# A change to a kernel

A Trainium2 kernel in raw Bass. Each change is traced through the code before it is run; then its result is given, and at the end why.

## The inputs

From the reference program:

~~~python
kernel_name = 'mk_conv_seq_d2_conv_nhwc512_r2_5fb94e'
~~~

The reference program's inputs, by name, type and shape:

~~~text
x: float32 [4, 32, 32, 256]
L0_conv_ln_g: float32 [256]
L0_conv_ln_b: float32 [256]
L0_conv_wq: float32 [256, 256]
L0_conv_bq: float32 [256]
L0_conv_wv: float32 [256, 256]
L0_conv_bv: float32 [256]
L0_conv_dw_w: float32 [256, 1, 7, 7]
L0_conv_dw_b: float32 [256]
L0_conv_pw_w: float32 [2, 256, 1, 1]
L0_conv_mq_w: float32 [256, 256]
L0_conv_mq_b: float32 [256]
L0_conv_mk_w: float32 [256, 256]
L0_conv_mk_b: float32 [256]
L0_conv_mv_w: float32 [256, 256]
L0_conv_mv_b: float32 [256]
L0_conv_mo_w: float32 [256, 256]
L0_conv_mo_b: float32 [256]
L0_conv_mlp_w: float32 [256, 256]
L0_conv_mlp_b: float32 [256]
L1_conv_w_theta: float32 [256, 32]
L1_conv_b_theta: float32 [32]
L1_conv_w_phi: float32 [256, 32]
L1_conv_b_phi: float32 [32]
L1_conv_w_g: float32 [256, 128]
L1_conv_b_g: float32 [128]
L1_conv_w_o: float32 [128, 256]
L1_conv_b_o: float32 [256]
L1_conv_sigma: float32 []
~~~

## The kernel

This version passes the check below. Parts that the changes do not touch are left out, as marked.

~~~python
from contextlib import ExitStack
import numpy as np
import concourse.bass as bass
from concourse import mybir
F32 = mybir.dt.float32
F32R = mybir.dt.float32r
I32 = mybir.dt.int32
ALU = mybir.AluOpType
ACT = mybir.ActivationFunctionType
AX = mybir.AxisListType
P = 128
B, H, W, C = 4, 32, 32, 256
HW = H * W
NT = HW // P
CB = C // P
R, KS = 2, 7
HG_, WG_ = H // R, W // R
S_ = HG_ * WG_
NH = 8
HD = C // NH
HQ = P // HD
NHG = NH // HQ
NJ = HW // C
C8, C2 = C // 8, C // 2
EPS = 1e-5
PADW = W + 2 * (KS // 2)
PLANE = 20
# ... lines 28 to 36 stand in the diff
K_YP = K_XP + 1
K_M32 = K_YP + NT
K_N = K_M32 + 32
def shape_constants():
# ... lines 41 to 53 left out
    def __init__(self, sem, per, unit=1):
        self.sem, self.per, self.unit = sem, per, unit
    def at(self, b, n):
        assert 1 <= n <= self.per
        return (b * self.per + n) * self.unit
class Use:
    def __init__(self, tile, filled, drained, earlier):
        self.tile, self.filled, self.drained = tile, filled, drained
        self.empty, self.full, self.done = earlier, earlier + 1, earlier + 1
# ... lines 63 to 69 left out
    def use(self, *key):
        return self.uses[key]
# ... lines 72 to 75 left out
def unit_of(b, s, back):
    at = UNITS * b + s - back
    return divmod(at, UNITS) if 0 <= at < UNITS * B else None
def slots():
    return [(b, s) for b in range(B + 1) for s in range(UNITS)] + [(B + 1, 0)]
# ... lines 81 to 86 left out
        cur, front, post, fin = b < B, n < B, 0 <= m < B, 0 <= mm < B
# ... lines 88 to 115 left out
        for half in range(2):
# ... lines 117 to 128 left out
def build(nc, a, out):
# ... lines 130 to 132 left out
    with ctx:
        def sb(name, shape, dt=F32):
# ... lines 135 to 141 stand in the diff
        w_qh = sb("w_qh", [P, CB, C])
# ... lines 143 to 145 left out
        mlp = sb("mlp", [P, CB, C])
# ... lines 147 to 149 left out
        bq_all = sb("bq_all", [P, 2, C])
# ... lines 151 to 157 stand in the diff
        bq_c, bv_c = cols[:, 0, 0:2], cols[:, 0, 2:4]
        mqb_c, mkb_c = cols[:, 1, 4:6], cols[:, 1, 6:8]
        lng_c, lnb_c, dwb_c = cols[:, 0, 8:10], cols[:, 0, 10:12], cols[:, 2, 12:14]
        pw_c = cols[:, 2, 14:18]
        bth_c, bph_c, bg_c = cols[:, 0, 18:19], cols[:, 0, 19:20], cols[:, 0, 20:21]
        sigma = sb("sigma", [P, 1])
        bqh_c, bkh_c = cols[:, 0, 22:24], cols[:, 0, 24:26]
# ... lines 165 to 170 stand in the diff
        qpad = sb("qpad", [P, 2, PLANE, PADW])
        cstack = sb("cstack", [P, 4, CROWS, PADW])
        gel = sb("gel", [P, CB, S_])
        pos = gel
        samp = gel
        hat_x = sb("hat_x", [P, S_])
        q_parts = sb("q_parts", [P, 2, NHG, HALF], F32R)
        k_parts = cstack[:].rearrange("p k r x -> p (k r x)")[:, 0:2 * NHG * S_].rearrange(
# ... lines 179 to 185 stand in the diff
        mx = sb("mx", [P, 2, 2, HQ])
        mx_t = sb("mx_t", [P, 2, S_], F32R)
# ... lines 188 to 190 left out
        z_all = sb("z_all", [P, 2, 2, NJ, C])
# ... lines 192 to 200 stand in the diff
        ph_st = sb("ph_st", [P, S_], F32R)
# ... lines 202 to 207 left out
        mx1_t = mx_t[96:96 + 4]
        tmp = prob[:].rearrange("p a h m s -> p (a h m s)")
# ... lines 210 to 218 stand in the diff
            "p (q r x) -> p q r x", q=2, r=PLANE)
# ... lines 220 to 228 left out
        dense = ring_of("dense", ps_d, dense_order())
# ... lines 230 to 232 left out
        def signal(name, per, unit=1):
            return Signal(sem(name), per, unit)
        setup_pe = sem("setup_products")
        setup_dve = sem("setup_copies")
        setup_pool = sem("setup_fills")
        minus_rows = sem("minus_rows")
# ... lines 239 to 253 stand in the diff
        hat_done = signal("hat_done", 1)
# ... lines 255 to 258 left out
        max_hi = signal("max_hi", UNITS)
        max_in = [signal(f"max_in{k}", UNITS, 16) for k in range(2)]
        den_log = signal("den_log", UNITS)
# ... lines 262 to 270 stand in the diff
        ph_step = signal("ph_step", 4)
        g_bias = signal("g_bias", 1)
        max1_hi = signal("max1_hi", 1)
        max1_in = signal("max1_in", 2, 16)
        rd1_step = signal("rd1_step", 2)
        out_stored = signal("out_stored", 2, 16)
        class Loads:
            def __init__(self, name):
                self.sem, self.pairs = sem(name), []
            def add(self, dst, src):
                self.pairs.append((dst, src))
            def add_matrix(self, dst, src):
                self.add(dst, src.rearrange("(t p) c -> p t c", p=P))
            def add_to_all_rows(self, dst, src):
                self.add(dst, src.rearrange("(a c) -> a c", a=1).broadcast_to([P, C]))
            def start(self, sp):
                for dst, src in self.pairs:
                    sp.dma_start(dst, src).then_inc(self.sem, 16)
            def wait(self, eng):
# ... lines 290 to 296 stand in the diff
        for n in range(2):
            for_norm.add_to_all_rows(bq_all[:, n, :], a["L0_conv_bq"])
        for at, name in ((0, "bq"), (2, "bv"), (4, "mq_b"), (6, "mk_b"), (8, "ln_g"), (10, "ln_b"), (12, "dw_b")):
# ... lines 300 to 315 left out
        for_fused.add_to_all_rows(mvb_all[:], a["L0_conv_mv_b"])
# ... lines 317 to 323 stand in the diff
        for_rest.add_matrix(w_g[:], a["L1_conv_w_g"])
# ... lines 325 to 329 left out
        def conv_tile(b, cb):
# ... lines 331 to 336 stand in the diff
        block = ctx.enter_context(nc.Block())
        @block.sync
        def _(sp):
# ... lines 340 to 365 left out
            def stack_q(b, half):
# ... lines 367 to 372 left out
                for hg in range(NHG):
                    for row, part in enumerate((0, 1, 0)):
                        sp.dma_start(
                            q_st[32 * row:32 * row + 32, hg * HQ:(hg + 1) * HQ, half * HALF:(half + 1) * HALF].bitcast(F32),
                            q_parts[:, part, hg, :].bitcast(F32)).then_inc(q_in[half].sem, 16)
            def stack_k(b):
                k = dense.use("kh", b)
                sp.wait_ge(k.drained, k.done)
# ... lines 381 to 399 stand in the diff
                    for jp in range(2):
                        k = dense.use("o", b, cb, jp)
                        sp.wait_ge(k.drained, k.done)
                    sp.dma_start(rows[:, cb], z[b % 2][:, cb]).then_inc(out_stored.sem, 16)
            def slot(b, s):
                n, m, mm = b + 1, b - 1, b - 2
# ... lines 406 to 413 stand in the diff
                    stack_q(b, 1)
                if s == 2:
                    if cur:
                        load_z(b)
                    if front:
                        stack_conv(n, 1)
                if s == 5 and front:
                    stack_q(n, 0)
                if s == 6 and front:
# ... lines 423 to 434 stand in the diff
# ... lines 435 to 443 left out
        def _(pe):
# ... lines 445 to 474 left out
            def setup_values():
# ... lines 476 to 482 stand in the diff
            def open_bank(ring, *key):
                k = ring.opening(*key)
                if k.empty:
                    pe.wait_ge(k.drained, k.empty)
                return k.tile
            def close_bank(ins, ring, *key):
                ins.then_inc(ring.use(*key).filled, 1)
            def read_by(ring, *key):
                k = ring.use(*key)
                pe.wait_ge(k.drained, k.done)
            def q_image(b, cb):
# ... lines 494 to 500 stand in the diff
                            ins = pe.matmul(ps[:, jj, :], xln[:, t, cb * P:(cb + 1) * P], wq[:, kt, :],
                                            start=kt == 0, stop=kt == 1)
                    close_bank(ins, dense, "qimg", b, cb, jp)
            def conv(b, cb):
                ps = open_bank(dense, "conv", b, cb)
                pe.wait_ge(conv_in[cb].sem, conv_in[cb].at(b, 4))
                for hi in range(2):
                    for dx in range(KS):
                        for k in range(4):
                            ins = pe.matmul(
                                ps[32 * k:32 * k + 32, 0, :], conv_w[:, cb * 4 + k, hi, dx, :],
                                conv_tile(b, cb)[:, k, 2 * hi:2 * hi + HG_, dx:dx + 2 * WG_ - 1:2],
                                start=hi == 0 and dx == 0, stop=hi == 1 and dx == KS - 1)
# ... lines 514 to 520 stand in the diff
# ... lines 521 to 614 left out
            def mlp_rows(b, cb):
                for jp in range(2):
                    ps = open_bank(dense, "mlp", b, cb, jp)
                    if jp == 0:
                        read_by(dense, "znt", b, cb, 0)
                        read_by(dense, "znt", b, cb, 1)
# ... lines 621 to 628 stand in the diff
                    ps = open_bank(dense, "yt", b, cb, kt)
                    if kt == 0:
                        pe.wait_ge(y_done.sem, y_done.at(b, 2 * cb + 2))
# ... lines 632 to 651 left out
            def max_rows1(b):
                ps = open_bank(dense, "mxt1", b)
                for lh in range(2):
                    read_by(s_ring, "s1", b, lh)
                    ins = pe.transpose(ps[0:4, 0, lh * P:(lh + 1) * P], mx1[:, lh, :], ident)
                close_bank(ins, dense, "mxt1", b)
# ... lines 658 to 672 left out
            def mix1(b):
                ps = open_bank(dense, "den", b)
                for lh in range(2):
# ... lines 676 to 682 stand in the diff
                    for jp in range(2):
# ... lines 684 to 686 left out
                        for jj in range(2):
# ... lines 688 to 694 stand in the diff
                n, m, mm = b + 1, b - 1, b - 2
                cur, front, post, fin = b < B, n < B, 0 <= m < B, 0 <= mm < B
# ... lines 697 to 769 left out
# ... lines 770 to 781 stand in the diff
            sample(0)
# ... lines 783 to 788 stand in the diff
            k = ring.use(*key)
            eng.wait_ge(k.filled, k.full)
            return k.tile
        def drain(ins, ring, *key):
            ins.then_inc(ring.use(*key).drained, 1)
        @block.scalar
        def _(act):
            tables = ["gelu"]
            def with_exp():
# ... lines 798 to 816 stand in the diff
                drain(act.activation(pos[:].rearrange("p a s -> p (a s)"), ps[:].rearrange("p a s -> p (a s)"),
# ... lines 818 to 846 left out
            def max_out(b, u):
                ps = await_bank(act, dense, "mxt", b, u)
                n = UNITS * b + u
# ... lines 850 to 855 stand in the diff
                if pr == 0 and UNITS * b + u >= 2:
                    await_bank(act, v_ring, "v", *divmod(UNITS * b + u - 2, UNITS))
                drain(act.activation(prob[:, u % 2, 2 * pr:2 * pr + 2].rearrange("p h m s -> p (h m) s"), ps_t[:],
# ... lines 859 to 868 left out
            def norm_turned(b, cb):
                for kt in range(CB):
                    ps = await_bank(act, dense, "znt", b, cb, kt)
                    drain(act.activation(zt[:, kt, cb * HALF:(cb + 1) * HALF], ps[:].rearrange("p a s -> p (a s)"),
                                         ACT.Identity, bias=lnb_c[:, kt:kt + 1], scale=lng_c[:, kt:kt + 1]),
                          dense, "znt", b, cb, kt)
# ... lines 875 to 899 stand in the diff
                drain(act.activation(prob1[:, :, lh * HALF:(lh + 1) * HALF],
# ... lines 901 to 907 stand in the diff
                    exps(*unit_of(b, s, 2), 0)
                if unit_of(b, s, 1):
# ... lines 910 to 915 stand in the diff
# ... lines 916 to 918 left out
                if s == 6 and post:
# ... lines 920 to 925 stand in the diff
                    exps(*unit_of(b, s, 2), 1)
                if s == 1 and post:
                    mlp_gelu(m, 0)
# ... lines 929 to 934 stand in the diff
                    conv_gelu(n, 1)
# ... lines 936 to 945 left out
# ... lines 946 to 954 stand in the diff
            query_hi(0, 0)
            offset_tanh(0)
            for_q.wait(act)
            hat_distances(0)
            hat_ramps(0)
# ... lines 960 to 972 stand in the diff
                for_conv.wait(dve)
# ... lines 974 to 994 left out
            def setup_values():
# ... lines 996 to 998 left out
# ... lines 999 to 1031 stand in the diff
                elif b >= 2:
# ... lines 1033 to 1048 left out
            def conv_out(b, cb):
                ps = await_bank(dve, dense, "conv", b, cb)
                drain(dve.tensor_scalar(gel[:, cb, :], ps[:, 0, :], dwb_c[:, cb:cb + 1], None, ALU.add),
                      dense, "conv", b, cb)
# ... lines 1053 to 1085 left out
            def normalise(b, u):
                hg, c0 = unit_at(u)
                dve.wait_ge(rden_done.sem, rden_done.at(b, u + 1))
# ... lines 1089 to 1095 stand in the diff
                    drain(dve.tensor_tensor(part, ps[:], part, ALU.add), dense, "z", b, cb, jp)
                for jp in range(2):
                    k = dense.use("z", b, cb, jp)
# ... lines 1099 to 1124 stand in the diff
                    src.rearrange("p a s -> p (a s)").rearrange("p (y i x k) -> p y x i k", i=2, k=2, x=W // 2),
                    AX.XY, ALU.max)
            def theta_phi(b, lh):
# ... lines 1128 to 1135 stand in the diff
                ps = await_bank(dve, dense, "g", b, lh)
                drain(pooled(ps[:], g_pool[:, lh * P:(lh + 1) * P]), dense, "g", b, lh)
            def phi_parts(b):
# ... lines 1139 to 1141 left out
                bias = bph_c[2 * C8:3 * C8]
# ... lines 1143 to 1183 left out
            def slot(b, s):
                n, m, mm = b + 1, b - 1, b - 2
                cur, front, post, fin = b < B, n < B, 0 <= m < B, 0 <= mm < B
# ... lines 1187 to 1190 left out
                if s == 2 and front:
# ... lines 1192 to 1213 stand in the diff
                    g_rows(m, 1)
# ... lines 1215 to 1220 stand in the diff
                    g_projected(m)
                if cur:
# ... lines 1223 to 1233 stand in the diff
                if s == 6 and post:
                    maxima1(m, 0)
                if s == 6 and front:
# ... lines 1237 to 1266 stand in the diff
# ... lines 1267 to 1271 left out
            for b, s in slots():
# ... lines 1273 to 1307 stand in the diff
            pool.memset(qpad0, 0.0).then_inc(setup_pool, 1)
            pool.memset(ones[:], 1.0).then_inc(setup_pool, 1)
            for_conv.wait(pool)
            for_q.wait(pool)
# ... lines 1312 to 1327 stand in the diff
        'L1_conv_w_theta', 'L1_conv_b_theta', 'L1_conv_w_phi', 'L1_conv_b_phi', 'L1_conv_w_g', 'L1_conv_b_g',
# ... lines 1329 to 1346 left out
~~~

## The check

Each version is built for the chip and then run in the instruction-level simulator with its race detector on. The run must end, and the outputs must be finite and agree with the reference within bounds. A version can fail by a data race, a semaphore race, a deadlock, NaN or inf, wrong values, a read of memory that it has not written, or a refusal by the build. The simulator fills memory that was never written with NaN and refuses most reads of bytes that still belong to an earlier tile. The race detector takes semaphore waits and drains, with what follows from them, as order. Queue order serves between TensorE's matmuls and transposes, except in the row-tile case below; on another engine it does not order a compute instruction's write after an earlier compute instruction's read, whatever the distance. It also counts as data races, when nothing orders them, two engines on one PSUM bank and 32-partition quadrant, reads included; two matmuls from different row tiles of one tiling mode into one bank and quadrant; and two Pool instructions in which different Q7 cores both read or both write the same 16 partitions, the cores being counted from each operand's start partition. A wait on an engine's compute instruction covers its earlier compute instructions. Most reads of SBUF or PSUM bytes last written under another tensor's name are refused, padding included.

## Change 1, to the kernel above

~~~diff
--- before.py
+++ after.py
@@ -28,9 +28,8 @@
 CROWS = HG_ + 2
 UNITS = NHG * NJ
 HALF = HW // 2
-NEWTON = 3
-RSQRT_STEPS = 3 + 3 * NEWTON
 N_ROWS = 21
+BIAS_ROWS = 33
 K_ID = 0
 K_REF = K_ID + P
 K_XP = K_REF + 2 * S_
@@ -135,7 +134,7 @@
             return ctx.enter_context(nc.sbuf_tensor(name, shape, dt))
         def sem(name):
             return ctx.enter_context(nc.semaphore(name))
-        consts = sb("consts", [P, K_N])
+        consts = sb("consts", [P, K_M32])
         ident = consts[:, K_ID:K_ID + P]
         refs = consts[:, K_REF:K_REF + 2 * S_]
         wq = sb("wq", [P, CB, C])
@@ -151,7 +150,6 @@
         lng_all = sb("lng_all", [P, C])
         lnb_all = sb("lnb_all", [P, C])
         mob_all = sb("mob_all", [P, C])
-        mlpb_all = sb("mlpb_all", [P, C])
         bo_all = sb("bo_all", [P, C])
         bvh_all = sb("bvh_all", [P, C])
         cols = sb("cols", [P, 3, 32])
@@ -165,6 +163,9 @@
         pw_all = sb("pw_all", [P, CB, 2, P])
         conv_w = sb("conv_w", [P, 8, 2, KS, 32])
         ones = sb("ones", [P, 32])
+        eps = sb("eps", [P, 1])
+        mlpb_hl = sb("mlpb_hl", [BIAS_ROWS, C], F32R)
+        ones_r = sb("ones_r", [BIAS_ROWS, P], F32R)
         xa = sb("xa", [P, NT, C])
         xln = sb("xln", [P, NT, C])
         hat = sb("hat", [P, NT, S_])
@@ -179,7 +180,7 @@
             "p (a g s) -> p a g s", a=2, g=NHG).bitcast(F32R)
         st1 = sb("st1", [P, NT, 6])
         mv1 = sb("mv1", [P, NT, 2])
-        rs1 = sb("rs1", [P, 4, NT])
+        rs1 = sb("rs1", [P, NT])
         k_st = sb("k_st", [P, 2, HQ, NHG, S_], F32R)
         q_st = sb("q_st", [P, NH, HW], F32R)
         vh = sb("vh", [P, 2, C])
@@ -192,9 +193,9 @@
         z = [z_all[:, k] for k in range(2)]
         zn = sb("zn", [P, NJ, C])
         mid = zn
-        st2 = sb("st2", [P, NT, 6])
+        st2 = st1
         mv2 = sb("mv2", [P, NT, 2])
-        rs2 = sb("rs2", [P, 4, NT])
+        rs2 = sb("rs2", [P, NT])
         zt = sb("zt", [P, CB, HW])
         prob1 = zt
         th_st = sb("th_st", [P, HW], F32R)
@@ -210,9 +211,11 @@
         t_wv, t_mqp, t_mkp, t_mv, t_wqt, t_wvt = [
             tmp[:, n * 512:(n + 1) * 512].rearrange("p (t c) -> p t c", t=2) for n in range(6)]
         t_bv = tmp[:, 3072:3072 + 256].rearrange("p (t c) -> p t c", t=2)
+        m32 = tmp[:, 3328:3328 + 32]
         t_mq = zt[:, 0, 0:512].rearrange("p (t c) -> p t c", t=2)
         t_mk = zt[:, 0, 512:1024].rearrange("p (t c) -> p t c", t=2)
         mvb_all = zt[:, 1, 0:C]
+        mlpb_all = hat_x
         vec_rows = zt[0:N_ROWS, 1, C:C + 3 * P].rearrange("p (n c) -> p n c", n=3)
         dw_g = zt[:, 1, 640:640 + 16 * KS].rearrange("p (k h x) -> p k h x", k=8, h=2)
         qpad0 = att[:].rearrange("p g s -> p (g s)")[:, 0:2 * PLANE * PADW].rearrange(
@@ -239,15 +242,16 @@
         D_ORDERS, D_WQT, D_COLS, D_MKP, D_WVT, D_QUERY, D_ALL = 2, 3, 4, 6, 7, 10, 13
         xa_in = signal("xa_in", 1, 16)
         z_in = signal("z_in", 1, 16)
-        z_biased = signal("z_biased", 2)
+        z_biased = signal("z_biased", 4)
+        bias_rows_done = sem("bias_rows_done")
         ln1_stat = signal("ln1_stat", NT)
         ln1_aggr = signal("ln1_aggr", NT)
-        rsqrt1 = signal("rsqrt1", RSQRT_STEPS + 1)
-        ln1_norm = signal("ln1_norm", NT)
-        ln1_scaled = signal("ln1_scaled", 2)
-        xln_ready = signal("xln_ready", 2)
+        ln1_log = signal("ln1_log", 1)
+        ln1_dev = signal("ln1_dev", 1)
+        ln1_scaled = signal("ln1_scaled", NT)
+        xln_ready = signal("xln_ready", NT)
         conv_in = [signal(f"conv_in{cb}", 4, 16) for cb in range(CB)]
-        conv_done = signal("conv_gelu", CB)
+        conv_done = signal("conv_gelu", 1)
         pos_step = signal("pos_step", 3)
         hat_dist = signal("hat_dist", 1 + NT)
         hat_relu = signal("hat_relu", 2)
@@ -262,9 +266,9 @@
         rden_done = signal("rden_done", UNITS)
         ln2_stat = signal("ln2_stat", NT)
         ln2_aggr = signal("ln2_aggr", NT)
-        rsqrt2 = signal("rsqrt2", 2 * RSQRT_STEPS)
+        ln2_log = signal("ln2_log", 2)
+        ln2_dev = signal("ln2_dev", 2)
         zn_done = signal("zn_done", NT)
-        gelu_done = signal("mlp_gelu", 4)
         y_done = signal("y_done", 4)
         th_hi = signal("th_hi", 2)
         th_lo = signal("th_lo", 2)
@@ -290,7 +294,8 @@
                 eng.wait_ge(self.sem, 16 * len(self.pairs))
         for_q, for_norm, for_conv, for_fused, for_rest = [
             Loads(f"loaded_for_{name}") for name in ("q", "norm", "conv", "fused", "rest")]
-        for_q.add(consts[:], a["shape_constants"])
+        for_q.add(consts[:], a["shape_constants"][:, 0:K_M32])
+        for_q.add(m32, a["shape_constants"][:, K_M32:K_N])
         for_q.add_matrix(wq[:], a["L0_conv_wq"])
         for_norm.add_to_all_rows(lng_all[:], a["L0_conv_ln_g"])
         for_norm.add_to_all_rows(lnb_all[:], a["L0_conv_ln_b"])
@@ -317,7 +322,7 @@
         for_rest.add_matrix(mo[:], a["L0_conv_mo_w"])
         for_rest.add_to_all_rows(mob_all[:], a["L0_conv_mo_b"])
         for_rest.add_matrix(mlp[:], a["L0_conv_mlp_w"])
-        for_rest.add_to_all_rows(mlpb_all[:], a["L0_conv_mlp_b"])
+        for_norm.add_to_all_rows(mlpb_all[:], a["L0_conv_mlp_b"])
         for row in range(3):
             for_rest.add_matrix(w_tp[:, :, row * C8:(row + 1) * C8], a["L1_conv_w_theta"])
         for_rest.add_matrix(w_tp[:, :, 3 * C8:4 * C8], a["L1_conv_w_phi"])
@@ -331,6 +336,8 @@
             return cstack0 if b == 0 and cb else cstack[:]
         def over_rows(row, n):
             return row[:].rearrange("p (a c) -> p a c", a=1).broadcast_to([P, n, C])
+        def by_rows_of(ps):
+            return ps.rearrange("p a s -> p (a s)").rearrange("p (q j) -> p j q", j=NJ)
         def unit_at(u):
             cb, hg, jp = u // 4, (u % 4) // 2, u % 2
             return hg, cb * HALF + jp * S_
@@ -381,19 +388,6 @@
                 for row, part in enumerate((0, 0, 1)):
                     sp.dma_start(k_st[32 * row:32 * row + 32, b % 2].rearrange("p h g s -> p h (g s)").bitcast(F32),
                                  k_parts[:, part].rearrange("p g s -> p (g s)").bitcast(F32)).then_inc(k_in.sem, 16)
-            def max_row(b, u):
-                hg, c0 = unit_at(u)
-                k = dense.use("mxt", b, u)
-                sp.wait_ge(k.drained, k.done)
-                for part in range(2):
-                    sp.dma_start(q_st[96 + part:97 + part, hg * HQ:(hg + 1) * HQ, c0:c0 + S_].bitcast(F32),
-                                 mx_t[32 * part:32 * part + HQ, u % 2, :].bitcast(F32)).then_inc(max_in[u % 2].sem, 16)
-            def max_rows1(b):
-                k = dense.use("mxt1", b)
-                sp.wait_ge(k.drained, k.done)
-                for part in range(2):
-                    sp.dma_start(th_st[96 + part:97 + part, :].bitcast(F32),
-                                 mx1_t[:, part, :].bitcast(F32)).then_inc(max1_in.sem, 16)
             def store(b):
                 rows = out_rows[b].rearrange("(k p j) c -> p k j c", k=2, j=NJ)
                 for cb in range(2):
@@ -406,8 +400,6 @@
                 cur, front, post, fin = b < B, n < B, 0 <= m < B, 0 <= mm < B
                 if s == 1 and front:
                     stack_conv(n, 0)
-                if unit_of(b, s, 1):
-                    max_row(*unit_of(b, s, 1))
                 if s == 0 and fin:
                     store(mm)
                 if s == 1 and cur:
@@ -423,12 +415,10 @@
                     if n + 1 < B:
                         load_a(n + 1)
                     stack_k(n)
-                if s == 7 and post:
-                    max_rows1(m)
             for_q.start(sp)
             load_a(0)
             for_norm.start(sp)
-            sp.wait_ge(setup_pool, 2)
+            sp.wait_ge(setup_pool, 3)
             for_conv.start(sp)
             for_fused.start(sp)
             for_rest.start(sp)
@@ -476,7 +466,7 @@
                 pe.wait_ge(setup_dve, D_WVT)
                 multiply_weights(t_wvt, t_mkp, ps_t[:, 2:4, :])
                 multiply_weights(t_wvt, t_mv, ps_s[:, 0:2, :])
-                pe.wait_ge(setup_pool, 7)
+                pe.wait_ge(setup_pool, 8)
                 for nt in range(2):
                     ins = pe.matmul(ps_s[:, 2, :], t_bv[:, nt, :], t_mv[:, nt, :], start=nt == 0, stop=nt == 1)
                 ins.then_inc(setup_pe, 1)
@@ -494,7 +484,7 @@
                 for jp in range(2):
                     ps = open_bank(dense, "qimg", b, cb, jp)
                     if cb == 0:
-                        pe.wait_ge(xln_ready.sem, xln_ready.at(b, jp + 1))
+                        pe.wait_ge(xln_ready.sem, xln_ready.at(b, (jp + 1) * NJ))
                     for jj in range(2):
                         for kt in range(2):
                             t = 4 * jp + 2 * jj + kt
@@ -514,7 +504,8 @@
                 close_bank(ins, dense, "conv", b, cb)
             def offsets(b):
                 ps = open_bank(dense, "off", b)
-                pe.wait_ge(conv_done.sem, conv_done.at(b, CB))
+                pe.wait_ge(conv_done.sem, conv_done.at(b, 1))
+                read_by(dense, "conv", b, 1)
                 for o in range(2):
                     for kt in range(CB):
                         ins = pe.matmul(ps[:, o, :], pw_all[:, kt, o, :], gel[:, kt, :], start=kt == 0, stop=kt == 1)
@@ -621,8 +612,9 @@
                     for jj in range(2):
                         j = 2 * jp + jj
                         for kt in range(CB):
-                            ins = pe.matmul(ps[:, jj, :], zt[:, kt, cb * HALF + j * P:cb * HALF + (j + 1) * P],
-                                            mlp[:, kt, :], start=kt == 0, stop=kt == 1)
+                            pe.matmul(ps[:, jj, :], zt[:, kt, cb * HALF + j * P:cb * HALF + (j + 1) * P],
+                                      mlp[:, kt, :], start=kt == 0, stop=False)
+                        ins = pe.matmul(ps[:, jj, :], ones_r[:], mlpb_hl[:], start=False, stop=True)
                     close_bank(ins, dense, "mlp", b, cb, jp)
             def turn_output(b, cb):
                 for kt in range(CB):
@@ -676,7 +668,7 @@
                     read_by(t_ring, "t1", b, lh)
                 for mt in range(2):
                     for q in range(4):
-                        rows = prob1[:, mt].rearrange("p (cb q r j) -> p q cb j r", cb=2, q=4, j=NJ)[:, q]
+                        rows = prob1[:, mt].rearrange("p (cb j q r) -> p q cb j r", cb=2, q=4, j=NJ)[:, q]
                         ins = pe.matmul(ps[32 * q:32 * q + 32, 0, :], ones[:], rows, start=mt == 0, stop=mt == 1)
                 close_bank(ins, dense, "den", b)
                 for cb in range(2):
@@ -688,7 +680,7 @@
                             j = 2 * jp + jj
                             for mt in range(2):
                                 ins = pe.matmul(ps[:, jj, :],
-                                                prob1[:, mt, cb * HALF + j:cb * HALF + j + NJ * P - NJ + 1:NJ],
+                                                prob1[:, mt, cb * HALF + j * P:cb * HALF + (j + 1) * P],
                                                 gwo[:, mt, :], start=mt == 0, stop=mt == 1)
                         close_bank(ins, dense, "o", b, cb, jp)
             def slot(b, s):
@@ -770,12 +762,12 @@
             q_image(0, 0)
             q_image(0, 1)
             setup_queries()
-            pe.wait_ge(setup_pool, 6)
+            pe.wait_ge(setup_pool, 7)
             conv(0, 0)
             conv(0, 1)
             pe.wait_ge(setup_dve, D_QUERY)
             queries(0, 0)
-            pe.wait_ge(setup_pool, 8)
+            pe.wait_ge(setup_pool, 9)
             offsets(0)
             setup_values()
             pe.wait_ge(setup_dve, D_ALL)
@@ -783,6 +775,7 @@
             keys(0)
             queries(0, 1)
             pe.wait_ge(minus_rows, 2)
+            pe.wait_ge(bias_rows_done, 6)
             for b, s in slots():
                 slot(b, s)
         def await_bank(eng, ring, *key):
@@ -798,19 +791,29 @@
                 if tables[0] != "exp":
                     act.preload_act_table_set("natural_log_exp_and_others")
                 tables[0] = "exp"
-            def row_norm(b):
-                act.wait_ge(rsqrt1.sem, rsqrt1.at(b, RSQRT_STEPS + 1))
-                if b:
-                    for hg in range(NHG):
-                        await_bank(act, dense, "qh", b - 1, 1, hg)
-                for t in range(NT):
-                    act.activation(xln[:, t, :], xa[:, t, :], ACT.Identity, bias=rs1[:, 0, t:t + 1],
-                                   scale=rs1[:, 1, t:t + 1]).then_inc(ln1_norm.sem, 1)
+            def row_deviation(b):
+                with_exp()
+                act.wait_ge(ln1_aggr.sem, ln1_aggr.at(b, NT))
+                act.activation(rs1[:], mv1[:, :, 1], ACT.Ln, bias=eps[:]).then_inc(ln1_log.sem, 1)
+                act.wait_ge(ln1_log.sem, ln1_log.at(b, 1))
+                act.activation(rs1[:], rs1[:], ACT.Exp, scale=-0.5).then_inc(ln1_dev.sem, 1)
+            def residual_deviation(b, cb):
+                with_exp()
+                rows = slice(cb * NJ, (cb + 1) * NJ)
+                act.wait_ge(ln2_aggr.sem, ln2_aggr.at(b, (cb + 1) * NJ))
+                act.activation(rs2[:, rows], mv2[:, rows, 1], ACT.Ln, bias=eps[:]).then_inc(ln2_log.sem, 1)
+                act.wait_ge(ln2_log.sem, ln2_log.at(b, cb + 1))
+                act.activation(rs2[:, rows], rs2[:, rows], ACT.Exp, scale=-0.5).then_inc(ln2_dev.sem, 1)
             def conv_gelu(b, cb):
                 tables[0] = "gelu"
-                k = dense.use("conv", b, cb)
-                act.wait_ge(k.drained, k.done)
-                act.activation(gel[:, cb, :], gel[:, cb, :], ACT.Gelu).then_inc(conv_done.sem, 1)
+                if cb == 0:
+                    k = dense.use("conv", b, cb)
+                    act.wait_ge(k.drained, k.done)
+                    act.activation(gel[:, cb, :], gel[:, cb, :], ACT.Gelu).then_inc(conv_done.sem, 1)
+                else:
+                    ps = await_bank(act, dense, "conv", b, cb)
+                    drain(act.activation(gel[:, cb, :], ps[:, 0, :], ACT.Gelu, bias=dwb_c[:, cb:cb + 1]),
+                          dense, "conv", b, cb)
             def offset_tanh(b):
                 tables[0] = "gelu"
                 ps = await_bank(act, dense, "off", b)
@@ -850,6 +853,16 @@
                 if n >= 2:
                     act.wait_ge(max_in[n % 2].sem, 32 * (n // 2))
                 act.activation(mx_t[0:HQ, u % 2, :], ps[0:HQ, 0, :], ACT.Copy).then_inc(max_hi.sem, 1)
+                act.wait_ge(max_hi.sem, max_hi.at(b, u + 1))
+                max_row(u, 0)
+            def max_row(u, part):
+                hg, c0 = unit_at(u)
+                act.dma_start(q_st[96 + part:97 + part, hg * HQ:(hg + 1) * HQ, c0:c0 + S_].bitcast(F32),
+                              mx_t[32 * part:32 * part + HQ, u % 2, :].bitcast(F32)).then_inc(max_in[u % 2].sem, 16)
+            def max_rest(b, u):
+                k = dense.use("mxt", b, u)
+                act.wait_ge(k.drained, k.done)
+                max_row(u, 1)
             def exps(b, u, pr):
                 with_exp()
                 await_bank(act, t_ring, "t", b, u, pr)
@@ -875,25 +888,32 @@
             def mlp_gelu(b, cb):
                 tables[0] = "gelu"
                 for jp in range(2):
-                    k = dense.use("mlp", b, cb, jp)
-                    act.wait_ge(k.drained, k.done)
-                    act.activation(mid[:, 2 * jp:2 * jp + 2, :], mid[:, 2 * jp:2 * jp + 2, :],
-                                   ACT.Gelu).then_inc(gelu_done.sem, 1)
+                    ps = await_bank(act, dense, "mlp", b, cb, jp)
+                    drain(act.activation(mid[:, 2 * jp:2 * jp + 2, :], ps[:], ACT.Gelu), dense, "mlp", b, cb, jp)
             def output_turned(b, cb):
                 for kt in range(CB):
                     ps = await_bank(act, dense, "yt", b, cb, kt)
                     drain(act.activation(
-                        zt[:, kt, cb * HALF:(cb + 1) * HALF].rearrange("p (q j) -> p j q", j=NJ),
-                        ps[:].rearrange("p a (c q) -> p (a c) q", c=2), ACT.Copy), dense, "yt", b, cb, kt)
+                        zt[:, kt, cb * HALF:(cb + 1) * HALF].rearrange("p (q j) -> p q j", j=NJ),
+                        ps[:].rearrange("p a (c q) -> p q (a c)", c=2), ACT.Copy), dense, "yt", b, cb, kt)
             def theta_hi(b, lh):
                 ps = await_bank(act, dense, "tp", b, lh)
-                act.activation(th_st[0:3 * C8, lh * HALF:(lh + 1) * HALF], ps[0:3 * C8].rearrange("p a s -> p (a s)"),
-                               ACT.Identity, bias=bth_c[0:3 * C8]).then_inc(th_hi.sem, 1)
+                act.activation(th_st[0:3 * C8, lh * HALF:(lh + 1) * HALF].rearrange("p (j q) -> p j q", j=NJ),
+                               by_rows_of(ps[0:3 * C8]), ACT.Identity, bias=bth_c[0:3 * C8]).then_inc(th_hi.sem, 1)
             def max_out1(b):
                 ps = await_bank(act, dense, "mxt1", b)
                 if b:
                     act.wait_ge(max1_in.sem, max1_in.at(b - 1, 2))
                 act.activation(mx1_t[:, 0, :], ps[0:4, 0, :], ACT.Copy).then_inc(max1_hi.sem, 1)
+                act.wait_ge(max1_hi.sem, max1_hi.at(b, 1))
+                max_row1(0)
+            def max_row1(part):
+                act.dma_start(th_st[96 + part:97 + part, :].bitcast(F32),
+                              mx1_t[:, part, :].bitcast(F32)).then_inc(max1_in.sem, 16)
+            def max_rest1(b):
+                k = dense.use("mxt1", b)
+                act.wait_ge(k.drained, k.done)
+                max_row1(1)
             def exps1(b, lh):
                 with_exp()
                 await_bank(act, t_ring, "t1", b, lh)
@@ -901,7 +921,7 @@
                                      ps_t[:].rearrange("p (m a) s -> p m (a s)", m=2), ACT.Exp), t_ring, "t1", b, lh)
             def slot(b, s):
                 n, m = b + 1, b - 1
-                front, post = n < B, 0 <= m < B
+                cur, front, post = b < B, n < B, 0 <= m < B
                 if s == 5 and front:
                     offset_tanh(n)
                 if unit_of(b, s, 2):
@@ -910,6 +930,8 @@
                     max_out(*unit_of(b, s, 1))
                 if unit_of(b, s, 3):
                     denominators(*unit_of(b, s, 3))
+                if unit_of(b, s, 1):
+                    max_rest(*unit_of(b, s, 1))
                 if s == 0 and post:
                     norm_turned(m, 0)
                 if s == 4 and post:
@@ -920,6 +942,9 @@
                     theta_hi(m, 1)
                 if s == 7 and post:
                     max_out1(m)
+                    max_rest1(m)
+                if s == 7 and n + 1 < B:
+                    row_deviation(n + 1)
                 if s == 7 and front:
                     query_hi(n, 1)
                 if unit_of(b, s, 2):
@@ -929,6 +954,7 @@
                 if s == 2 and post:
                     output_turned(m, 0)
                 if s == 3 and post:
+                    residual_deviation(m, 1)
                     theta_hi(m, 0)
                 if s == 4 and front:
                     conv_gelu(n, 0)
@@ -946,9 +972,10 @@
                 if s == 7 and post:
                     exps1(m, 0)
                     exps1(m, 1)
-                if s == 7 and n + 1 < B:
-                    row_norm(n + 1)
-            row_norm(0)
+                if s == 7 and cur:
+                    residual_deviation(b, 0)
+            act.wait_ge(setup_pool, 1)
+            row_deviation(0)
             conv_gelu(0, 0)
             conv_gelu(0, 1)
             act.wait_ge(setup_dve, D_QUERY)
@@ -960,13 +987,15 @@
             sampled(0)
             key_hi(0)
             query_hi(0, 1)
-            row_norm(1)
+            row_deviation(1)
             for b, s in slots():
                 slot(b, s)
         @block.vector
         def _(dve):
             dve.memset(k_st[96:98].bitcast(F32), -1.0).then_inc(minus_rows, 1)
             dve.memset(ph_st[96:98, :].bitcast(F32), -1.0).then_inc(minus_rows, 1)
+            dve.memset(ones_r[:].bitcast(F32), 1.0).then_inc(bias_rows_done, 1)
+            dve.memset(mlpb_hl[:].bitcast(F32), 0.0).then_inc(bias_rows_done, 1)
             def setup_copy(dst, src):
                 dve.tensor_copy(dst, src).then_inc(setup_dve, 1)
             def setup_orders():
@@ -999,33 +1028,36 @@
                 setup_copy(w_vh[:], ps_s[:, 0:2, :])
                 dve.wait_ge(setup_pe, 8)
                 dve.tensor_tensor(bvh_all[:], ps_s[:, 2, :], mvb_all[:], ALU.add).then_inc(setup_dve, 1)
-            def rsqrt(sig, b, first, var, w):
-                y, t, v = w[:, 1], w[:, 2], w[:, 3]
-                n = [first]
-                def step(ins):
-                    ins.then_inc(sig.sem, 1)
-                    n[0] += 1
-                    dve.wait_ge(sig.sem, sig.at(b, n[0]))
-                step(dve.tensor_scalar(v, var, EPS, None, ALU.add))
-                step(dve.tensor_scalar(t.bitcast(I32), v.bitcast(I32), 1, None, ALU.logical_shift_right))
-                step(dve.tensor_scalar(y.bitcast(I32), t.bitcast(I32), -1.0, float(0x5F3759DF), ALU.mult, ALU.add))
-                for _ in range(NEWTON):
-                    step(dve.tensor_tensor(t, y, y, ALU.mult))
-                    step(dve.scalar_tensor_tensor(t, t, -0.5, v, ALU.mult, ALU.mult))
-                    step(dve.scalar_tensor_tensor(y, t, 1.5, y, ALU.add, ALU.mult))
+            def bias_row_parts():
+                for_norm.wait(dve)
+                dve.wait_ge(bias_rows_done, 2)
+                lo = BIAS_ROWS - 1
+                dve.tensor_copy(mlpb_hl[0:1], mlpb_all[0:1]).then_inc(bias_rows_done, 1)
+                dve.tensor_copy(mlpb_hl[lo:lo + 1], mlpb_all[lo:lo + 1]).then_inc(bias_rows_done, 1)
+                dve.wait_ge(bias_rows_done, 4)
+                dve.tensor_tensor(mlpb_hl[lo:lo + 1], mlpb_all[lo:lo + 1], mlpb_hl[lo:lo + 1].bitcast(F32),
+                                  ALU.subtract).then_inc(bias_rows_done, 1)
             def row_stats(b):
                 dve.wait_ge(xa_in.sem, xa_in.at(b, 1))
-                if b:
-                    dve.wait_ge(ln1_norm.sem, ln1_norm.at(b - 1, NT))
                 for t in range(NT):
                     dve.bn_stats(st1[:, t, :], xa[:, t, :]).then_inc(ln1_stat.sem, 1)
                 dve.wait_ge(ln1_stat.sem, ln1_stat.at(b, NT))
                 for t in range(NT):
                     dve.bn_aggr(mv1[:, t, :], st1[:, t, :]).then_inc(ln1_aggr.sem, 1)
-                dve.wait_ge(ln1_aggr.sem, ln1_aggr.at(b, NT))
-                rsqrt(rsqrt1, b, 0, mv1[:, :, 1], rs1)
-                dve.scalar_tensor_tensor(rs1[:, 0], mv1[:, :, 0], -1.0, rs1[:, 1], ALU.mult,
-                                         ALU.mult).then_inc(rsqrt1.sem, 1)
+            def row_norm(b, tiles):
+                if b and 0 in tiles:
+                    for hg in range(NHG):
+                        await_bank(dve, dense, "qh", b - 1, 1, hg)
+                if 0 in tiles:
+                    dve.wait_ge(ln1_aggr.sem, ln1_aggr.at(b, NT))
+                for t in tiles:
+                    dve.scalar_tensor_tensor(xln[:, t, :], xa[:, t, :], mv1[:, t, 0:1], lng_all[:], ALU.subtract,
+                                             ALU.mult).then_inc(ln1_scaled.sem, 1)
+                dve.wait_ge(ln1_dev.sem, ln1_dev.at(b, 1))
+                for t in tiles:
+                    dve.wait_ge(ln1_scaled.sem, ln1_scaled.at(b, t + 1))
+                    dve.scalar_tensor_tensor(xln[:, t, :], xln[:, t, :], rs1[:, t:t + 1], lnb_all[:], ALU.mult,
+                                             ALU.add).then_inc(xln_ready.sem, 1)
             def q_image(b, cb):
                 if b and cb:
                     dve.wait_ge(conv_in[0].sem, conv_in[0].at(b, 4))
@@ -1089,7 +1121,7 @@
                 drain(dve.tensor_tensor(att[:, hg, c0:c0 + S_], ps_v[:, 0, :], rden[:], ALU.mult), v_ring, "v", b, u)
             def residual(b, cb):
                 if cb == 0:
-                    dve.wait_ge(z_biased.sem, z_biased.at(b, 2))
+                    dve.wait_ge(z_biased.sem, z_biased.at(b, 4))
                 for jp in range(2):
                     ps = await_bank(dve, dense, "z", b, cb, jp)
                     part = z[b % 2][:, cb, 2 * jp:2 * jp + 2, :]
@@ -1099,26 +1131,27 @@
                     dve.wait_ge(k.drained, k.done)
                     for jj in range(2):
                         j = 2 * jp + jj
-                        dve.bn_stats(st2[:, cb * NJ + j, :], z[b % 2][:, cb, j, :]).then_inc(ln2_stat.sem, 1)
+                        dve.bn_stats(st2[:, j, :], z[b % 2][:, cb, j, :]).then_inc(ln2_stat.sem, 1)
                 first, last = cb * NJ, (cb + 1) * NJ
                 dve.wait_ge(ln2_stat.sem, ln2_stat.at(b, last))
                 for n in range(first, last):
-                    dve.bn_aggr(mv2[:, n, :], st2[:, n, :]).then_inc(ln2_aggr.sem, 1)
-                dve.wait_ge(ln2_aggr.sem, ln2_aggr.at(b, last))
-                rsqrt(rsqrt2, b, RSQRT_STEPS * cb, mv2[:, first:last, 1], rs2[:, :, first:last])
+                    dve.bn_aggr(mv2[:, n, :], st2[:, n - first, :]).then_inc(ln2_aggr.sem, 1)
+            def residual_norm(b, cb):
+                dve.wait_ge(ln2_dev.sem, ln2_dev.at(b, cb + 1))
                 if cb:
                     dve.wait_ge(y_done.sem, y_done.at(b, 2))
                 elif b:
                     dve.wait_ge(y_done.sem, y_done.at(b - 1, 4))
                 for j in range(NJ):
-                    n = first + j
-                    dve.tensor_scalar(zn[:, j, :], z[b % 2][:, cb, j, :], mv2[:, n, 0:1], rs2[:, 1, n:n + 1],
+                    n = cb * NJ + j
+                    dve.tensor_scalar(zn[:, j, :], z[b % 2][:, cb, j, :], mv2[:, n, 0:1], rs2[:, n:n + 1],
                                       ALU.subtract, ALU.mult).then_inc(zn_done.sem, 1)
-            def mlp_bias(b, cb):
+            def outputs(b, cb):
                 for jp in range(2):
-                    ps = await_bank(dve, dense, "mlp", b, cb, jp)
-                    drain(dve.tensor_tensor(mid[:, 2 * jp:2 * jp + 2, :], ps[:], over_rows(mlpb_all, 2), ALU.add),
-                          dense, "mlp", b, cb, jp)
+                    k = dense.use("mlp", b, cb, jp)
+                    part = z[b % 2][:, cb, 2 * jp:2 * jp + 2, :]
+                    dve.wait_ge(k.drained, k.done)
+                    dve.tensor_tensor(part, part, mid[:, 2 * jp:2 * jp + 2, :], ALU.add).then_inc(y_done.sem, 1)
             def pooled(src, dst):
                 return dve.tensor_reduce(
                     dst.rearrange("p (y x) -> p y x", x=W // 2),
@@ -1128,8 +1161,8 @@
                 ps = await_bank(dve, dense, "tp", b, lh)
                 dve.wait_ge(th_hi.sem, th_hi.at(b, lh + 1))
                 mid_rows, n = slice(C8, 2 * C8), slice(lh * HALF, (lh + 1) * HALF)
-                dve.scalar_tensor_tensor(th_st[mid_rows, n], ps[mid_rows].rearrange("p a s -> p (a s)"),
-                                         bth_c[mid_rows], th_st[mid_rows, n].bitcast(F32), ALU.add,
+                part = th_st[mid_rows, n].rearrange("p (j q) -> p j q", j=NJ)
+                dve.scalar_tensor_tensor(part, by_rows_of(ps[mid_rows]), bth_c[mid_rows], part.bitcast(F32), ALU.add,
                                          ALU.subtract).then_inc(th_lo.sem, 1)
                 drain(pooled(ps[3 * C8:4 * C8], ph_pool[:, lh * P:(lh + 1) * P]), dense, "tp", b, lh)
             def g_rows(b, lh):
@@ -1192,22 +1225,22 @@
                     q_image(n, 1)
                 if unit_of(b, s, 1):
                     maxima_lo(*unit_of(b, s, 1))
+                if s == 0 and post:
+                    residual_norm(m, 0)
                 if unit_of(b, s, 3):
                     normalise(*unit_of(b, s, 3))
                 if s == 0 and fin:
                     result(mm)
                 if s == 0 and cur:
                     maxima(b, s, 0)
-                if s == 1 and post:
-                    mlp_bias(m, 0)
+                if s == 0 and front:
+                    row_norm(n, range(NT))
                 if s == 2 and cur:
                     value_rows(b)
                 if s == 2 and front:
                     conv_out(n, 0)
                 if s == 3 and post:
                     residual(m, 1)
-                if s == 4 and front:
-                    conv_out(n, 1)
                 if s == 6 and post:
                     theta_phi(m, 1)
                     phi_parts(m)
@@ -1215,6 +1248,8 @@
                     g_biased(m)
                 if s == 7 and post:
                     maxima1_lo(m)
+                if s == 7 and n + 1 < B:
+                    row_stats(n + 1)
                 if s == 7 and front:
                     query_lo(n, 1)
                 if s == 7 and post:
@@ -1223,11 +1258,14 @@
                     maxima(b, s, 1)
                 if s == 0 and front:
                     q_image(n, 0)
+                if s == 1 and post:
+                    outputs(m, 0)
                 if s == 3 and post:
+                    residual_norm(m, 1)
                     theta_phi(m, 0)
                     g_rows(m, 0)
                 if s == 4 and post:
-                    mlp_bias(m, 1)
+                    outputs(m, 1)
                 if s == 5 and front:
                     query_lo(n, 0)
                     hats(n)
@@ -1237,30 +1275,23 @@
                     key_lo(n)
                 if s == 6 and post:
                     maxima1(m, 1)
-                if s == 7 and n + 1 < B:
-                    row_stats(n + 1)
                 if s == 7 and cur:
                     if b == 0:
                         for_rest.wait(dve)
                     residual(b, 0)
             row_stats(0)
             for_norm.wait(dve)
-            for half in range(2):
-                part = xln[:, half * NJ:(half + 1) * NJ, :]
-                dve.wait_ge(ln1_norm.sem, ln1_norm.at(0, (half + 1) * NJ))
-                dve.tensor_tensor(part, part, over_rows(lng_all, NJ), ALU.mult).then_inc(ln1_scaled.sem, 1)
-                dve.wait_ge(ln1_scaled.sem, ln1_scaled.at(0, half + 1))
-                dve.tensor_tensor(part, part, over_rows(lnb_all, NJ), ALU.add).then_inc(xln_ready.sem, 1)
+            row_norm(0, range(NT))
             setup_orders()
-            dve.wait_ge(setup_pool, 3)
+            dve.wait_ge(setup_pool, 4)
             q_image(0, 0)
             setup_columns()
-            dve.wait_ge(setup_pool, 4)
+            dve.wait_ge(setup_pool, 5)
             q_image(0, 1)
             setup_queries()
+            bias_row_parts()
             dve.wait_ge(setup_dve, D_QUERY)
             conv_out(0, 0)
-            conv_out(0, 1)
             query_lo(0, 0)
             positions(0)
             setup_values()
@@ -1273,35 +1304,13 @@
                 slot(b, s)
         @block.gpsimd
         def _(pool):
-            def row_scale(b):
-                for half in range(2):
-                    part = xln[:, half * NJ:(half + 1) * NJ, :]
-                    pool.wait_ge(ln1_norm.sem, ln1_norm.at(b, (half + 1) * NJ))
-                    pool.tensor_tensor(part, part, over_rows(lng_all, NJ), ALU.mult).then_inc(ln1_scaled.sem, 1)
-                    pool.wait_ge(ln1_scaled.sem, ln1_scaled.at(b, half + 1))
-                    pool.tensor_tensor(part, part, over_rows(lnb_all, NJ), ALU.add).then_inc(xln_ready.sem, 1)
-            def outputs(b, cb):
-                for jp in range(2):
-                    part = z[b % 2][:, cb, 2 * jp:2 * jp + 2, :]
-                    pool.wait_ge(gelu_done.sem, gelu_done.at(b, 2 * cb + jp + 1))
-                    pool.tensor_tensor(part, part, mid[:, 2 * jp:2 * jp + 2, :], ALU.add).then_inc(y_done.sem, 1)
             def bias_rows(b):
                 pool.wait_ge(z_in.sem, z_in.at(b, 1))
                 for half in range(2):
-                    part = z[b % 2][:, half]
-                    pool.tensor_tensor(part, part, over_rows(mob_all, NJ), ALU.add).then_inc(z_biased.sem, 1)
-            def slot(b, s):
-                m = b - 1
-                if s == 2 and 0 <= m < B:
-                    outputs(m, 0)
-                if s == 3 and b < B:
-                    if b == 0:
-                        for_rest.wait(pool)
-                    bias_rows(b)
-                if s == 5 and 0 <= m < B:
-                    outputs(m, 1)
-                if s == 7 and b + 2 < B:
-                    row_scale(b + 2)
+                    for jp in range(2):
+                        part = z[b % 2][:, half, 2 * jp:2 * jp + 2, :]
+                        pool.tensor_tensor(part, part, over_rows(mob_all, 2), ALU.add).then_inc(z_biased.sem, 1)
+            pool.memset(eps[:], EPS).then_inc(setup_pool, 1)
             pool.memset(dw_g[:], 0.0).then_inc(setup_pool, 1)
             pool.memset(vec_rows[:], 0.0).then_inc(setup_pool, 1)
             pool.memset(qpad[:], 0.0).then_inc(setup_pool, 1)
@@ -1312,16 +1321,16 @@
             pool.tensor_tensor(
                 conv_w[:].rearrange("p k h x c -> p (k h x) c"),
                 dw_g[:].rearrange("p k h (x a) -> p (k h x) a", a=1).broadcast_to([P, 8 * 2 * KS, 32]),
-                consts[:, K_M32:K_M32 + 32].rearrange("p (a c) -> p a c", a=1).broadcast_to([P, 8 * 2 * KS, 32]),
+                m32.rearrange("p (a c) -> p a c", a=1).broadcast_to([P, 8 * 2 * KS, 32]),
                 ALU.mult).then_inc(setup_pool, 1)
             pool.wait_ge(setup_dve, D_COLS)
             pool.tensor_copy(t_bv, bv_c.rearrange("p (t a) -> p t a", a=1).broadcast_to([P, 2, P])).then_inc(setup_pool, 1)
             pool.tensor_copy(pw_all[:].rearrange("p t o c -> p o t c"),
                              pw_c.rearrange("p (o t a) -> p o t a", o=2, a=1).broadcast_to([P, 2, CB, P])
                              ).then_inc(setup_pool, 1)
-            row_scale(1)
-            for b, s in slots():
-                slot(b, s)
+            for_rest.wait(pool)
+            for b in range(B):
+                bias_rows(b)
 _INS = ['x', 'L0_conv_ln_g', 'L0_conv_ln_b', 'L0_conv_wq', 'L0_conv_bq', 'L0_conv_wv', 'L0_conv_bv', 'L0_conv_dw_w',
         'L0_conv_dw_b', 'L0_conv_pw_w', 'L0_conv_mq_w', 'L0_conv_mq_b', 'L0_conv_mk_w', 'L0_conv_mk_b',
         'L0_conv_mv_w', 'L0_conv_mv_b', 'L0_conv_mo_w', 'L0_conv_mo_b', 'L0_conv_mlp_w', 'L0_conv_mlp_b',
~~~

### Trace

1. Hunks in order.
- Constants: `NEWTON`, `RSQRT_STEPS` go; `BIAS_ROWS = 33`.
- `consts` shrinks to `K_M32` columns; `m32 = tmp[:, 3328:3360]` in `prob` takes the rest.
- `mlpb_all` becomes `hat_x`; new `eps`, `mlpb_hl` [33,256] F32R, `ones_r` [33,128] F32R.
- `rs1`, `rs2` become [P,NT]; `st2 = st1`.
- Signals: `z_biased` per 4, `bias_rows_done`, `ln1_log/dev`, `ln2_log/dev`, `xln_ready` per 8, `conv_done` per 1; `gelu_done`, `ln1_norm`, `rsqrt*` go.
- Loads: `m32` in `for_q`; `mlpb_all` in `for_norm`.
- SP: `max_row`, `max_rows1` move to ACT; `setup_pool` thresholds rise by 1.
- PE: `q_image`, `offsets` waits; bias matmul in `mlp_rows`; `prob1` order in `mix1`; new `pe.wait_ge(bias_rows_done, 6)`.
- ACT: Ln/Exp deviations; Gelu reads the "conv" and "mlp" banks; new layouts of `zt` and `th_st`.
- DVE: two memsets, `bias_row_parts`, `row_norm`, `residual_norm`, `outputs`, slot order.
- Pool: `row_scale`, `outputs` and the slot loop go; `memset(eps)` first; `bias_rows` for all b in a plain loop.

2. `setup_pool`. The new first increment is `memset(eps)`. Sequence: eps 1, `dw_g` 2, `vec_rows` 3, `qpad` 4, `qpad0` 5, `ones` 6, `conv_w` 7, `t_bv` 8, `pw_all` 9. The waits are SP 3, DVE 4 and 5, PE 7, 9 and 8, ACT 1. Every printed wait but ACT's new one names the same producer as before, and 9 is reachable.

3. `bias_rows_done`: can it reach 6? It is a fresh `sem(...)`, starting at 0. All increments are on DVE:
- `dve.memset(ones_r[:]...).then_inc(bias_rows_done, 1)`: 1.
- `dve.memset(mlpb_hl[:]...).then_inc(bias_rows_done, 1)`: 2.
- `bias_row_parts`: `dve.wait_ge(bias_rows_done, 2)` passes; the copy into `mlpb_hl[0:1]` gives 3, the copy into `mlpb_hl[32:33]` gives 4.
- `dve.wait_ge(bias_rows_done, 4)` passes; the `tensor_tensor` subtract gives 5.

`bias_row_parts()` is called once, after `setup_queries()` in the DVE prologue. It has no loop. The name is new in this change, so every use stands in the diff, and no sixth increment exists. The total is 5. PE executes `pe.wait_ge(bias_rows_done, 6)` after `pe.wait_ge(minus_rows, 2)` and before `for b, s in slots()`. That wait is never met, on any schedule. PE never enters its slot loop.

4. What follows from step 3. The slot work of ACT and DVE calls `await_bank`, which does `eng.wait_ge(k.filled, k.full)`, and only PE's `close_bank` increments `filled`. ACT's `max_out(0, 0)` in slot (0,1) waits on "mxt", which PE fills only in its slots. DVE's `maxima_lo` blocks in the same way. SP's `store` waits on the "o" banks being drained. The run cannot end. The remaining question is whether another fault occurs before this stall, so the prologues and the Pool loop are traced next.

5. Operand legality at build.
- The subtract has inputs `mlpb_all[32:33]` and `mlpb_hl[32:33]`; both start at partition 32, the same quadrant, and so does the output.
- The bias matmul has `lhsT` `ones_r` [33,128] and `rhs` `mlpb_hl` [33,256], both F32R from partition 0, into `ps[:, jj, :]` [128,256]. The shapes agree: K=33, M=128, N=256. The Trainium skill does not say whether a float32r matmul with K=33 may end a group opened by fp32 matmuls with K=128; this stays a small build risk.
- ACT `dma_start` uses `bitcast(F32)` on both sides, so no cast is asked of HWDGE.
- `row_norm` reads one pointer scalar per instruction, all operands from partition 0.
- `act.activation(..., ACT.Ln, bias=eps[:])` uses a [128,1] pointer bias, written before `setup_pool` reaches 1.

6. Space. Removed per partition: 128 B of `consts`, 1024 B `mlpb_all`, 192 B `st2`, 2×96 B of `rs`. Added: 4 + 1024 + 512 B. Removed 1536, added 1540, before padding. The total cannot be formed.

7. `mlpb_all = hat_x`. `hat_x` is [128,256], equal to [P,C]. The `for_norm` DMA writes it under the name `hat_x`; `bias_row_parts` does `for_norm.wait(dve)` before reading. The later overwrite is presumably ACT's `hat_distances(0)`, whose body is left out. DVE runs `positions(0)` after `bias_row_parts`, and a `pos_step` wait would cover the earlier DVE reads. Whether that wait stands there is not printed.

8. `m32` in `prob`. `t_bv` ends at 3072+256 = 3328, so `m32` at 3328..3359 does not overlap it. `prob` viewed as 2×4×2×256 = 4096 columns holds it. Pool reads it after `for_q.wait(pool)`, whose count follows `len(self.pairs)`. The first `exps` write to `prob` needs a PE slot, which is never reached.

9. First layer norm, b=0. DVE: `row_stats(0)` gives `ln1_aggr` 8. ACT waits for 8, runs Ln, waits `ln1_log` 1, runs Exp, gives `ln1_dev` 1. `row_norm(0)` waits `ln1_aggr` 8, then `ln1_dev` 1, then `ln1_scaled` t+1, and `xln_ready` reaches 8. PE waits for 4 and 8. ACT's `row_deviation(1)` rewrites `rs1` after `ln1_aggr` 16, issued by DVE after its `rs1` reads, provided `row_stats(1)` remains in the unprinted prologue tail. `row_stats(1)` rewrites `st1` and `mv1`; DVE's own waits on `ln1_scaled` cover the earlier `bn_aggr` and `mv1` reads, and `ln1_dev` covers ACT's read. Ordered.

10. Conv prologue. `conv_out(0,0)` drains bank cb=0; ACT's Gelu gives `conv_done` 1. For cb=1, ACT awaits the bank and drains it, the single drain now that `conv_out(0,1)` is gone. `offsets` waits `conv_done` 1 and `read_by(dense, "conv", b, 1)`, so both halves of `gel` are complete before the matmuls read them.

11. Pool loop. `bias_rows(0)` waits for `z_in` 16, which `load_z(0)` supplies in SP slot (0,2), after `stack_q(0,1)` and `stack_conv(1,0)`. If SP gets there, Pool makes four adds on disjoint rows of `z[0]`, with both inputs starting at partition 0, and `z_biased` reaches 4 as `residual` expects. `bias_rows(1)` then blocks, since SP's later slots need PE. No conflict arises.

12. Steady-state changes: the `st2 = st1` alias with `row_stats` just before `residual(b,0)` in slot 7, the reordered `th_st` and `prob1` columns, and the split `max_in` DMAs (32 per unit, matching `32 * (n // 2)`). All need PE slots, so none executes before the stall.

13. Weighing. The wait for 6 on a semaphore whose five increments are all printed is certain on every schedule and stops PE before its first slot. A build refusal of the mixed fp32/float32r group (step 5) or a race on `hat_x` (step 7) would come earlier but is only possible, and neither is shown by the printed lines. The forecast is a deadlock at `pe.wait_ge(bias_rows_done, 6)`.

Verdict before the run: it deadlocks (chance of passing: 2 in 100).

### Result

The version deadlocked.

~~~text
DeadlockException: Deadlock detected!
simulate(): machine quiescent with 19 timeline(s) still parked — deadlock:
  core 0 I-133: parked on SemWait { wait: SyncWait { sync_type: semaphore, id: 104, ant_name: Some("dense1_drained"), wait_mode: sem_ge_imm, wait_value: Some(5), wait_reg: None }, receive_overhead_ns: 0 }
  core 0 I-3223: parked on SemWait { wait: SyncWait { sync_type: semaphore, id: 100, ant_name: Some("dense0_filled"), wait_mode: sem_ge_imm, wait_value: Some(6), wait_reg: None }, receive_overhead_ns: 8 }
  core 0 I-4207: parked on SemWait { wait: SyncWait { sync_type: semaphore, id: 106, ant_name: Some("scores0_filled"), wait_mode: sem_ge_imm, wait_value: Some(1), wait_reg: None }, receive_overhead_ns: 7 }
  core 0 I-509: parked on SemWait { wait: SyncWait { sync_type: semaphore, id: 119, ant_name: Some("bias_rows_done"), wait_mode: sem_ge_imm, wait_value: Some(6), wait_reg: None }, receive_overhead_ns: 12 }
  core 0 I-5180: parked on SemWait { wait: SyncWait { sync_type: semaphore, id: 117, ant_name: Some("z_in"), wait_mode: sem_ge_imm, wait_value: Some(16), wait_reg: None }, receive_overhead_ns: 35 }
[cut]
~~~

## Trying a fix

Step 3 of the trace found this: I-509 is parked on `bias_rows_done` for 6, while the printed increments total 5. The repair makes PE wait for 5, the subtract that completes `mlpb_hl`; no write is missing that would justify another increment.

~~~diff
--- before.py
+++ after.py
@@ -776,5 +776,5 @@
             queries(0, 1)
             pe.wait_ge(minus_rows, 2)
-            pe.wait_ge(bias_rows_done, 6)
+            pe.wait_ge(bias_rows_done, 5)
             for b, s in slots():
                 slot(b, s)
~~~

The fifth increment comes from the last DVE write of `mlpb_hl`, after both memsets and both copies, so PE enters its slots with complete bias rows. The count stays one-shot and no space is added. The stall hid all slot work: the `st2 = st1` alias, the new column orders, the mixed fp32 and float32r bank and the DMAs moved to ACT now run for the first time. The printed waits appear to order them. Chance of passing: 88 in 100.

The patched version passed the check.

The run confirms that the literal was the fault: with `pe.wait_ge(bias_rows_done, 5)` the check passes, though the patched version was not run on a chip. This is a cure: PE still waits for the subtract, the last write of `mlpb_hl`. It gives up no part of the change and adds no order. The other hunks passed only together, so none is proven alone.

## Why change 1 failed

A `wait_ge` on a semaphore passes only when the increments reach its value, as the simulator applies it here. Before the change there was no `mlpb_hl` to wait for: VectorE added `mlpb_all` itself in `mlp_bias`.

A chip would hang too (not run): the Trainium skill, "Debugging Trainium Hangs", names unsatisfiable semaphore waits as a cause of hangs.

The trace in hindsight. Step 3 decided it and holds: the count of printed increments against the literal of the wait.

The message refines steps 4 and 11. `z_in` never reached 16, so "If SP gets there" did not come about, and GpSimd likely parked in `bias_rows(0)`. VectorE likely stopped at `maxima`, on `scores0_filled`, before `maxima_lo`.

The patched version keeps the mixed fp32/float32r group (step 5), the `hat_x` alias (step 7) and the changes of step 12. The build accepts them and the simulator reports no fault.

Steps 7 and 9 rested on left-out lines (`hat_distances`, `row_stats(1)`), and step 8 on an inferred shape of `prob`.

Step 12 misplaces `row_stats`: the change moves it ahead of `query_lo(n, 1)` in slot 7, so it no longer stands just before `residual(b, 0)`. The verdict does not rest on this.

To carry over. When a change adds a raw semaphore with a literal wait value, list every `then_inc` on it, multiply by how often each line runs, and compare the total with each `wait_ge`. A wait above the total stalls that engine on every schedule.
